# A change to a kernel

A Trainium2 kernel in raw Bass. Each change is traced through the code before it is run; then its result is given, and at the end why.

## The inputs

The reference program's inputs, by name, type and shape:

~~~text
L0_attn_x: float32 [2, 1024, 128]
L0_attn_w_qkv: float32 [128, 384]
L0_attn_w_out: float32 [128, 128]
L0_attn_head_scales: float32 [8]
L0_ffn_norm1_w: float32 [128]
L0_ffn_norm2_w: float32 [128]
L0_ffn_Wq: float32 [128, 128]
L0_ffn_Wdkv: float32 [64, 128]
L0_ffn_Wuk: float32 [128, 64]
L0_ffn_Wuv: float32 [128, 64]
L0_ffn_Wo: float32 [128, 128]
L0_ffn_ln_g: float32 [64]
L0_ffn_ln_b: float32 [64]
L0_ffn_gate_w: float32 [4, 128]
L0_ffn_gate_b: float32 [4]
L0_ffn_W1: float32 [4, 512, 128]
L0_ffn_b1: float32 [4, 512]
L0_ffn_W2: float32 [4, 128, 512]
L0_ffn_b2: float32 [4, 128]
~~~

## The kernel

This version passes the check below. Parts that the changes do not touch are left out, as marked.

~~~python
import struct
from contextlib import ExitStack
import numpy as np
import concourse.bass as bass
from concourse.bass import IndirectOffsetOnAxis
from concourse import mybir
F32 = mybir.dt.float32
BF16 = mybir.dt.bfloat16
I32 = mybir.dt.int32
ALU = mybir.AluOpType
ACT = mybir.ActivationFunctionType
AX_X = mybir.AxisListType.X
P = 128
B, T, C = 2, 1024, 128
NT = B * T // P
TB = T // P
NB = B * T // 512
HG = 4
VW = 32
E, HID = 4, 512
HC = HID // P
LAT = 64
SLOTS = 3
# ... lines 24 to 34 left out
        self.groups = B * self.gb
        self.gw = HG * hd
        self.kprod = len(products) * hd
PRODUCTS = [(0, 0), (0, 1), (1, 0), (1, 1), (0, 2), (2, 0)]
ATT = [Attention(0, 16, PRODUCTS, 16 ** -0.5), Attention(1, 8, PRODUCTS, 8 ** -0.5)]
HALF = P // 2
MAXIMA = 3
# ... lines 42 to 44 left out
HALVED = range(ATT[0].groups + 1)
SORTED = [(0, (0, 1))]
DENSE = [(b, i) for b in range(B) for i in range(2) if not any(b == sb and i in si for sb, si in SORTED)]
def tokens_of(s):
    b, blocks = SORTED[s]
    return [TB * b + 4 * i + t for i in blocks for t in range(4)]
# ... lines 51 to 64 left out
END = [max(s for s in range(NS) if STEPS[s][0] == qb) for qb in range(T // 512)]
# ... lines 66 to 71 left out
UNITS = exp_units()
NU = len(UNITS)
LAST_UNIT = [max(v for v in range(NU) if UNITS[v][0] == s) for s in range(NS)]
# ... lines 75 to 91 left out
MOST = {"scores": 2, "row maxima": 2, "turns": 2, "side": 3}
# ... lines 93 to 97 left out
def attention():
    out = []
    total = HG * sum(st[3] for st in STEPS)
    for F in range(NF):
        passed, done = 0, {}
        for v, (st, _, nh) in enumerate(UNITS):
            out.append((F + passed / total, ("scores", F, v)))
            passed += 2 * nh * STEPS[st][3]
            done[st] = F + passed / total
        for st in range(NS):
            if STEPS[st][4]:
                out.append((done[st], ("mask", F, st)))
            out.append((done[st], ("pv", F, st)))
            if st in END:
                q = END.index(st)
                out += [(done[st], ("evac", F, q)), (done[st], ("turn", F, q))]
    return out
MAX_AHEAD, MAX_LENGTH = 1.2, 0.9
def maxima_steps():
    out = []
    for F in range(NF):
        first = F - (MAX_AHEAD if F else 1.0)
        for u in range(NX):
            out.append((first + MAX_LENGTH * u / NX, ("max", F, u)))
        for q in ((0, 1) if F == 0 else (2,)):
            pos = first + MAX_LENGTH * (NX0 / NX if (F, q) == (0, 0) else 1)
            out += [(pos, (kind, F, q)) for kind in ("combine", "turnmax", "rows")]
# ... lines 125 to 157 left out
def by_rows(s):
    n, J = len(tokens_of(s)), rows_of_tiles(s)
    out = [("rank", s), ("places", s)] + [("scatter", s, t) for t in range(n)]
# ... lines 161 to 164 left out
    out += [("collect", s, t) for t in range(n)]
    return out + [("collected", SORTED[s][0], i) for i in SORTED[s][1]]
READER = {"rank": "places", "row_turn": "row_feat", "tile_hidden": "tile_relu", "tile_out": "tile_sum", "feed": "feat", "y": "residual", "latent": "lat_copy", "lat_turn": "lat_feat", "v_proj": "v_out",
          "gate": "pick", "hidden": "relu", "expert": "pick_up"}
def spread(steps, first, last):
# ... lines 170 to 175 stand in the diff
        out.extend((pos, stream, s) for pos, s in steps)
    for b in range(B):
        for i in range(2):
            add(("first", b, i), spread(before_first(b, i), *FIRST[b][i]))
            add(("before", b, i), spread(between(b, i), *BETWEEN[b][i]))
            add(("after", b, i), spread(ready(b, i), *READY[b][i]))
            if (b, i) in DENSE:
                add("result", spread(experts(b, i), *EXPERTS[b][i]))
            add("result", spread(results(b, i), *RESULTS[b][i]))
    for s in range(len(SORTED)):
# ... lines 186 to 192 stand in the diff
    add("once", [(F - 2, ("ones", F)) for F in range(ATT[0].groups, ATT[0].groups + SLOTS)])
    return out
FIRST = [[(-2.0, -1.5), (-1.6, -1.1)], [(-0.5, 0.0), (-0.1, 0.4)]]
BETWEEN = [[(1.2, 1.21), (2.0, 2.01)], [(3.4, 4.9), (4.1, 5.6)]]
READY = [[(7.4, 7.9), (8.1, 8.4)], [(11.4, 11.6), (12.1, 12.2)]]
# ... lines 198 to 200 left out
OWN_LANE = {"evac": "out of banks", "turn": "out of banks", "combine": "row maxima", "turnmax": "row maxima",
            "rows": "row maxima", "proj": "projections", "rotate": "projections", "rotated": "projections",
            "v_proj": "values", "v_out": "values"}
OWN_LANE |= {kind: kind for kind in (
    "scatter", "sorted", "row_turn", "row_feat", "bring", "tile_hidden", "tile_relu", "tile_out", "tile_sum", "tile_store",
    "collect", "rank_made", "hidden", "relu", "expert", "pick_up", "x1", "x12", "scores", "pv", "mask", "copy_v", "quiet",
                                     "pads", "ones", "halves", "weights", "moe_weights", "b2_parts", "partners")}
def lane(stream, step):
    kind = step[0]
    if kind in ("max", "load"):
        return step[:4] if kind == "load" else step[:2]
# ... lines 212 to 216 left out
PE, DVE, ACTE, POOL, SP = "pe", "dve", "act", "pool", "sp"
HOP = 0.07
AFTER_ISSUE = {PE: 0.17, DVE: 0.0, ACTE: 0.0, POOL: 0.0, SP: 2.2}
URGENT = 0.6
FEED, BACKLOG = 0.2, 2.0
SP_IDLE = 5.0
COSTS = {"rank": (PE, 0.7), "places": (DVE, 2.8), "scatter": (POOL, 1.27), "sorted": (SP, 0.4),
         "bring": (POOL, 1.1), "row_turn": (PE, 0.2), "row_feat": (ACTE, 0.3), "tile_hidden": (PE, 1.3), "tile_relu": (ACTE, 1.2), "tile_out": (PE, 1.4),
# ... lines 225 to 231 stand in the diff
         "hat": (POOL, 1.3), "x12": (POOL, 1.3), "gate": (PE, 0.95), "pick": (DVE, 2.1), "hidden": (PE, 1.0),
         "relu": (ACTE, 0.6), "expert": (PE, 1.15), "pick_up": (DVE, 1.4), "layer_norm": (DVE, 1.4), "out": (SP, 0.5),
         "copy_v": (POOL, 0.66), "pads": (POOL, 3.6), "ones": (POOL, 4.0), "halves": (POOL, 1.7), "weights": (SP, 5.2), "moe_weights": (SP, 1.1),
         "partners": (POOL, 2.4), "quiet": (PE, 0.0)}
def costs(step):
    kind = step[0]
    if kind == "scores":
# ... lines 239 to 241 left out
        return [(PE, rounds * (cols / 2400 + 0.03)), (ACTE, 0.17 + 2 * cols / 1180)]
    if kind == "max":
# ... lines 244 to 246 left out
        return [(PE, rounds * ((masked + nh * w) / 2400 + 0.03)), (DVE, 0.15 + 2 * nh * w / 960)]
    if kind == "pv":
        return [(PE, 0.16 + 0.00165 * STEPS[step[2]][3])]
    if kind == "turn":
        return [(PE, 0.6), (DVE, 0.65)]
    if kind == "turnmax":
        return [(PE, 0.12), (DVE, 1.25)]
    if kind == "load":
        queue = POOL if step[1:3] == (0, 1) else SP
        return [(queue, 0.55 * len(PRODUCTS) if queue == POOL else 0.34 * len(PRODUCTS) * (1 + GROUPS[step[1]][0].n))]
    if kind == "b2_parts":
        return [(DVE, 3.0), (SP, 1.2)]
    if kind == "r1":
        return [(DVE, 0.7) if step[1] < 8 else (POOL, 1.17)]
    if kind == "lo":
        return [(DVE, 0.7) if step[1] < 4 else (POOL, 1.17)]
    if kind == "root" and step[4] == 0:
        return [(DVE, 0.4 if step[1] == "x1" else 0.2)]
    if kind == "root" and step[1] in ("x1", "latent"):
        return [(DVE, 0.95)]
    if kind == "expert" and step[4] == 0:
        return [(PE, 1.45)]
    return [COSTS[kind]]
START = {PE: 5.0, DVE: 6.5, ACTE: 1.0, POOL: 6.4, SP: 4.5}
# ... lines 271 to 274 left out
def needs(step):
    kind, *a = step
    last_group = lambda n, b: ATT[0].groups * n + ATT[n].gb * (b + 1) - 1
# ... lines 278 to 307 left out
        return [("v_proj", *a)] + [("copy_v", last_group(0, a[1]))] * a[0]
    if kind == "copy_v":
        at, g = GROUPS[a[0]]
        return [("v_out", at.n, g // at.gb, i) for i in range(2)] + [("pv", a[0] - VSLOTS, NS - 1)] * (a[0] >= VSLOTS)
    if kind == "load":
        F, k, half = a
        at, g = GROUPS[F]
        out = [("store", block_of(at.n, g // at.gb, k, i)) for i in ((half,), (half,), (0, 1))[half]]
        if F >= SLOTS:
            out.append(("scores", F - SLOTS, NU - 1))
        return out + [("ones", F)] * (at.n == 1 and F < ATT[0].groups + SLOTS)
    if kind == "ones":
        return [("scores", a[0] - SLOTS, NU - 1)]
    if kind == "max":
        F, u = a
        half = (u >= NX0) if F in HALVED else 2
        out = [("load", F, k, h) for k in range(2) for h in ((0, 1) if half is True else (int(half),))]
        return out + [("pads", F)] * (F < SLOTS) + [("halves",)] * (F == ATT[0].groups)
    if kind == "combine":
        return []
    if kind == "turnmax":
        return [("combine", *a)]
    if kind == "rows":
        return [("turnmax", *a)]
    if kind == "scores":
        F, v = a
        if F == 0:
            return [("rows", 0, int(UNITS[v][0] > END[0]))]
        return [("rows", F, 2)]
    if kind == "mask":
        return [("scores", a[0], LAST_UNIT[a[1]])]
    if kind == "pv":
        F, st = a
        out = [("mask", F, st) if STEPS[st][4] else ("scores", F, LAST_UNIT[st]), ("copy_v", F)]
        if st in [min(s for s in range(NS) if STEPS[s][0] == q) for q in range(2)]:
            before = (F, 0) if st > END[0] else (F - 1, 1)
            out += [("evac", *before)] * (before[0] >= 0)
        return out
    if kind == "evac":
        return [("pv", a[0], END[a[1]])]
    if kind == "turn":
        return [("evac", *a)]
# ... lines 350 to 405 left out
    if kind == "b2_parts":
        return [("weights",), ("store", 5), ("rows", 1, 2)]
    if kind == "partners":
        return [("weights",)]
    if kind == "weights":
        return [("rows", 0, 1)]
    if kind == "moe_weights":
        return [("rows", 2, 2)]
    if kind == "quiet":
        return [("turn", NF - 1, 1)]
    if kind == "rank_made":
        return [("rows", 1, 2)]
    if kind == "collected":
        return [("collect", sorted_set(*a), t) for t in range(len(tokens_of(sorted_set(*a))))] + [("x12", *a)]
# ... lines 420 to 424 left out
SORTED_KINDS = {"places", "scatter", "sorted", "row_turn", "row_feat", "bring", "tile_hidden", "tile_relu", "tile_out",
# ... lines 426 to 429 left out
    before = lambda what, k: [(what, s, j - k)] * (j >= k)
# ... lines 431 to 435 left out
        return [("places", s), ("lo", 15), ("moe_weights",)] + before("tile_hidden", 2)
# ... lines 437 to 468 left out
def order(wanted):
# ... lines 470 to 532 left out
    while any(lanes.values()):
        best = []
        for name, waiting in lanes.items():
# ... lines 536 to 538 left out
            if at is not None:
                best.append((at[0], waiting[0][0], name, 0, at[1]))
# ... lines 541 to 589 left out
def plan():
    nth, turn_of, seen = {}, {}, {}
    for s in SCHEDULE:
# ... lines 593 to 595 left out
        nth[s] = seen[kind]
        if kind == "feed" and s[1][:3] == "att":
            assert ("turn", ATT[0].groups * int(s[1][3]) + ATT[int(s[1][3])].gb * (s[2] + 1) - 1, s[3]) in nth, s
# ... lines 599 to 603 left out
def nth(*step):
    return NTH[step]
def build(nc, a, out):
    ctx = ExitStack()
    with ctx:
        def sb(name, shape, dt=F32):
            return ctx.enter_context(nc.sbuf_tensor(name, shape, dt))
        def sem(name):
            return ctx.enter_context(nc.semaphore(name))
# ... lines 613 to 635 left out
        cos = sb("cos", [P, T])
        sin = sb("sin", [P, T])
# ... lines 638 to 644 left out
        xn = sb("xn", [P, NT, C])
        feat = sb("feat", [P, B * T])
# ... lines 647 to 653 left out
        vall = sb("vall", [P, B * T])
# ... lines 655 to 666 left out
        qs = sb("qs", [P, SLOTS, HG * T], BF16)
        ks = sb("ks", [P, SLOTS, HG, T], BF16)
# ... lines 669 to 672 left out
        mparts = sb("mparts", [P, SLOTS, HG, TB, 2])
        nmax = sb("nmax", [P, SLOTS + 1, HG * TB])
        nrow = sb("nrow", [HG * TB, 2, P])
        nparts = sb("nparts", [HG * TB, SLOTS + 1, 3, P], BF16)
# ... lines 677 to 688 left out
        place = sb("place", [P, TB, E])
# ... lines 690 to 692 left out
        expert_of = sb("expert_of", [P, TB + E - 1], I32)
        scr = [[nc.dram_tensor(f"scr{n}{k}", [3, B, C, T], BF16, kind="Internal").ap() for k in "qk"]
# ... lines 695 to 697 left out
        done = {k: sem("done_" + k) for k in STEP_KINDS if k not in (
            "scores", "max", "store", "load", "rows", "out", "quiet", "weights", "moe_weights", "scatter", "sorted", "tile_store", "collect", "turn", "turnmax",
            "b2_parts", "combine")}
        x_in = [sem(f"x_in{n}") for n in range(NB)]
        wqkv_in, geo_in, w_in, cs_in, moe_in, b2_in = (
            sem(n) for n in ("wqkv_in", "geo_in", "w_in", "cs_in", "moe_in", "b2_in"))
        made, logs = sem("made"), sem("logs")
        order_made, rows_set = sem("order_made"), sem("rows_set")
        scattered, collected_in = sem("scattered"), [sem(f"collected_in{i}") for i in range(2)]
        sorted_in = [sem(f"sorted_in{p}") for p in range(-(-(TB + E - 1) // PIECES))]
        y_stored = [sem(f"y_stored{k}") for k in range(2)]
        dchain, gchain = sem("dchain"), sem("gchain")
        wk_made, b2_split, b2_moved = sem("wk_made"), sem("b2_split"), sem("b2_moved")
        scored, exped = sem("scored"), sem("exped")
        given, taken = sem("given"), sem("taken")
        combined = sem("combined")
        ns_hi, ns_mid, np_ready = sem("ns_hi"), sem("ns_mid"), sem("np_ready")
        rc_done = sem("rc_done")
        stored = [sem(f"stored{i}") for i in range(PARTS)]
        qk_in = [[sem(f"qk_in{i}{j}") for j in range(2)] for i in range(SLOTS)]
        k_first = [sem(f"k_first{j}") for j in range(2)]
        rows_first, rows_in, out_done = sem("rows_first"), sem("rows_in"), sem("out_done")
        block = ctx.enter_context(nc.Block())
        def queries(F, more, h, lo, n):
            at = GROUPS[F][0]
            if at.n == 0:
                first = HG * 512 * (lo // 512) + h * 512 + lo % 512
                return qs[0:P - MAXIMA + more, F % SLOTS, first:first + n]
            base, first = HALF * (h // 2), h % 2 * T + lo
            return qs[base:base + HALF - MAXIMA + more, F % SLOTS, first:first + n]
        def keys(F, more, h, lo, n):
            at = GROUPS[F][0]
            if at.n == 0:
                return ks[0:P - MAXIMA + more, F % SLOTS, h, lo:lo + n]
            base = HALF * (h // 2)
            return ks[base:base + HALF - MAXIMA + more, F % SLOTS, h % 2, lo:lo + n]
        def loaded(F, i):
# ... lines 735 to 741 stand in the diff
        def stored_value(M):
            return 16 * (M // PARTS + 1)
        def scores_at(F, v):
            s, _, nh = UNITS[v]
            first = BANK_OF["scores", F, v]
# ... lines 747 to 753 left out
        def by_group(at, b):
            return vall[:, b * T:(b + 1) * T].rearrange("p (g i w) -> p g i w", g=at.gb, i=TB)
        def root_rows(of, t):
            rows = {"x1": slice(0, 2), "result": slice(0, 1), "latent": slice(1, 2), "rms1": slice(1, 2)}[of]
            return (rstd[:, rows.start + k:rows.stop + k, t] for k in (0, 2, 4))
# ... lines 759 to 764 left out
        def columns(b, i):
            return slice(b * T + i * 512, b * T + i * 512 + 512)
        def load(queue, F, k, half):
            at, g = GROUPS[F]
            for i in ((half,), (half,), (0, 1))[half]:
                M = block_of(at.n, g // at.gb, k, i)
# ... lines 771 to 773 left out
            elif F >= SLOTS:
                queue.wait_ge(scored, (F - SLOTS + 1) * NU)
            cols = (slice(0, T // 2), slice(T // 2, T), slice(0, T))[half]
            for j, pair in enumerate(at.products):
                src = scr[at.n][k][pair[k]].rearrange("b c t -> (b c) t")[g * at.gw:(g + 1) * at.gw, cols]
                if at.n == 1:
                    for pair_of in range(2):
                        first = HALF * pair_of + j * at.hd
                        to = (qs, ks)[k][first:first + at.hd, F % SLOTS]
                        to = (to[:, 0:2 * T].rearrange("p (h t) -> p h t", h=2) if k == 0 else to[:, 0:2, :])[:, :, cols]
                        heads = src[pair_of * at.gw // 2:(pair_of + 1) * at.gw // 2, :]
                        queue.dma_start(to, heads.rearrange("(h d) t -> d h t", d=at.hd)).then_inc(qk_in[F % SLOTS][half % 2], 16)
                    continue
                part = slice(j * at.hd, (j + 1) * at.hd)
                if k == 1:
                    to = ks[part, F % SLOTS, :, cols]
                else:
                    to = qs[part, F % SLOTS, (slice(0, HG * 512), slice(HG * 512, HG * T), slice(0, HG * T))[half]]
                    to = to.rearrange("p (h t) -> p h t", h=HG)
                queue.dma_start(to, src.rearrange("(h d) t -> d h t", d=at.hd)).then_inc(
                    k_first[half] if (F, k) == (0, 1) else qk_in[F % SLOTS][half % 2], 16)
        @block.sync
        def _(sp):
            x_view = a["x"].rearrange("b (t p) c -> p (b t) c", p=P)
            for n in range(NB):
                sp.dma_start(x0[:, 4 * n:4 * n + 4, :], x_view[:, 4 * n:4 * n + 4, :]).then_inc(x_in[n], 16)
                if n == 0:
                    sp.dma_start(w_qkv[:, :], a["w_qkv"]).then_inc(wqkv_in, 16)
                    sp.dma_start(hs[:, :], a["hs"]).then_inc(geo_in, 16)
                    sp.dma_start(sign[:, :, :], a["sign"].rearrange("p (h j) -> p h j", j=3)).then_inc(geo_in, 16)
            def weights():
                for dst, src in [(w_out[:, :], "w_out"), (wq2[:, 0, :], "WqT"), (wdkv[:, :], "WdkvT"),
# ... lines 806 to 809 left out
                    sp.dma_start(dst, a[src]).then_inc(w_in, 16)
                sp.dma_start(b2, a["b2"]).then_inc(b2_in, 16)
                sp.dma_start(cos[:, :], a["cos"]).then_inc(cs_in, 16)
                sp.dma_start(sin[:, :], a["sin"]).then_inc(cs_in, 16)
            def moe_weights():
                for dst, src in [(w1[:, :], "W1T"), (w2[:, :, :], "W2T"), (b1[:, :], "b1T")]:
                    sp.dma_start(dst, a[src]).then_inc(moe_in, 16)
                sp.dma_start(numbers[:, :], a["numbers"]).then_inc(rows_set, 16)
                any_rows = a["x"].rearrange("b t c -> (b t) c")[0:P * (TB + E - 1), :]
                sp.dma_start(rows_in_order[:, :], any_rows).then_inc(rows_set, 16)
            def sorted_rows(s, p):
                j = slice(PIECES * p, min(PIECES * p + PIECES, rows_of_tiles(s)))
                sp.wait_ge(scattered, 16 * len(tokens_of(s)))
                if p == 0:
                    sp.wait_ge(done["lo"], nth("lo", 15))
                sp.dma_start(xs[:, j, :], rows_in_order.rearrange("(j p) c -> p j c", p=P)[:, j, :]).then_inc(sorted_in[p], 16)
            def tile_store(s, j):
                sp.wait_ge(done["tile_sum"], nth("tile_sum", s, j))
                sp.dma_start(rows_out[j * P:(j + 1) * P, :], tile_y[:, j % 2, :]).then_inc(y_stored[j % 2], 16)
            def move_b2():
                sp.wait_ge(b2_split, 3)
                for p in range(3):
                    sp.dma_start(b2p[p:p + 1, :], b2s[:, p, :]).then_inc(b2_moved, 16)
            def store(M):
                n, b, k, i = split_block(M)
                sp.wait_ge(done["lo"], nth("lo", M))
                dst = scr[n][k][:, b, :, i * 512:(i + 1) * 512]
                sp.dma_start(dst.rearrange("a c t -> c a t"), parts[:, M % PARTS, :, :]).then_inc(stored[M % PARTS], 16)
            def rows(F, q):
                n, place, nth_split = maxima_of(F, q)
                sp.wait_ge(np_ready, nth_split)
                cols = (slice(0, HG * 512), slice(HG * 512, HG * T), slice(0, HG * T))[q]
# ... lines 842 to 851 stand in the diff
                        to = to.rearrange("a (c x) -> a c x", c=2)
                    sp.dma_start(to, src).then_inc(rows_in if q else rows_first, 16)
            o_view = out.rearrange("b (t p) c -> p (b t) c", p=P)
            for kind, *args in SCHEDULE:
                if kind == "store":
                    store(*args)
                elif kind == "load" and args[:2] != [0, 1]:
                    load(sp, *args)
                elif kind == "rows":
                    rows(*args)
# ... lines 862 to 871 left out
                elif kind == "out":
                    b, i = args
                    sp.wait_ge(done["layer_norm"], nth("layer_norm", 2, b, i))
                    sp.dma_start(tiles(o_view, b, i), tiles(xn, b, i)).then_inc(out_done, 16)
            sp.wait_ge(out_done, 16 * NB)
        @block.gpsimd
        def _(pool):
# ... lines 879 to 899 left out
            def halves_of(slot, part, n):
                return (ks[part, slot, :, :].rearrange("p h t -> p (h t)")[:, 0:n].bitcast(F32),
                        qs[part, slot, 0:n].bitcast(F32))
            def pads(slot):
                pool.wait_ge(*before)
                keys32, queries32 = halves_of(slot, slice(96, P), HG * T)
# ... lines 906 to 908 left out
            def halves():
# ... lines 910 to 913 left out
                for first, base in ((0, HALF), (HALF, 0)):
                    part = slice(first, first + HALF)
# ... lines 916 to 920 left out
            def partners():
                pool.wait_ge(w_in, 16 * 12)
                half = ATT[1].hd // 2
                for w in (wq2, wuk):
                    own = w[:, 0, :].rearrange("p (h d) -> p h d", d=2 * half)
                    pair = w[:, 1, :].rearrange("p (h d) -> p h d", d=2 * half)
                    pool.tensor_scalar(pair[:, :, 0:half], own[:, :, half:2 * half], -1.0, None, ALU.mult).then_inc(done["partners"], 1)
                    pool.tensor_copy(pair[:, :, half:2 * half], own[:, :, 0:half]).then_inc(done["partners"], 1)
            def ones(F):
                pool.wait_ge(scored, (F - SLOTS + 1) * NU)
                pool.wait_ge(*before)
                for first in (32, HALF + 32):
                    keys32, queries32 = halves_of(F % SLOTS, slice(first, first + 32), 2 * T)
# ... lines 934 to 945 left out
            def mask(F, s):
                p = pr[:, s % PSLOTS, :, 0:P]
                pool.wait_ge(exped, nth("scores", F, LAST_UNIT[s]))
                pool.affine_select(out=p, in_=p, compare_op=ALU.is_ge, fill=0.0, base=0,
                                   pattern=[[0, HG], [1, P]], channel_multiplier=-1).then_inc(done["mask"], 1)
# ... lines 951 to 955 left out
                pool.memset(first_tile[:, :], 0.0).then_inc(order_made, 1)
                pool.wait_ge(order_made, 4)
                pool.affine_select(out=below[:, :], in_=below[:, :], compare_op=ALU.is_ge, fill=0.0,
                                   base=-1, pattern=[[1, P]], channel_multiplier=-1).then_inc(done["rank_made"], 1)
            def scatter(s, t):
# ... lines 961 to 966 stand in the diff
                                        xn[:, tokens_of(s)[t], :], None).then_inc(scattered, 16)
            def bring(s, j):
                pool.wait_ge(done["places"], nth("places", s))
                pool.wait_ge(done["rotate"], nth("rotate", 15, 1))
                if j >= 2:
                    pool.wait_ge(done["tile_hidden"], nth("tile_hidden", s, j - 2))
                e = pool.value_load(expert_of[0:1, j:j + 1], min_val=0, max_val=E - 1)
                pool.tensor_copy(cos[:, j % 2 * HID:(j % 2 + 1) * HID], w1[:, bass.ds(e * HID, HID)]).then_inc(done["bring"], 1)
            def collect(s, t):
# ... lines 976 to 979 left out
                pool.indirect_dma_start(xn[:, tokens_of(s)[t], :], None, rows_out[:, :],
                                        IndirectOffsetOnAxis(ap=place_of[:, t:t + 1], axis=0)).then_inc(collected_in[t // 4], 16)
            for step in SCHEDULE:
                kind, *args = step
                if kind == "load" and args[:2] == [0, 1]:
                    load(pool, *args)
# ... lines 986 to 1008 left out
                elif kind == "mask":
                    mask(*args)
                elif kind == "rotated":
                    M, = args
# ... lines 1013 to 1015 left out
                    pool.tensor_tensor(rope[:, 2, :], rope[:, 0, :], rope[:, 1, :], ALU.add).then_inc(done["rotated"], 1)
                elif kind == "r1" and args[0] >= 8:
                    M, = args
# ... lines 1019 to 1022 left out
                elif kind == "lo" and args[0] >= 4:
                    M, = args
# ... lines 1025 to 1029 left out
                elif kind == "x1":
                    b, i = args
                    pool.wait_ge(done["root"], nth("root", "x1", b, (i,), 1))
                    for t in range(TB * b + 4 * i, TB * b + 4 * i + 4):
                        last = pool.tensor_scalar(x1[:, t, :], xn[:, t, :], mv[:, t, 0:1], rstd[:, 2, t:t + 1],
                                                  ALU.subtract, ALU.mult)
                    last.then_inc(done["x1"], 1)
                elif kind == "hat":
# ... lines 1038 to 1041 left out
                    pool.tensor_tensor(tiles(xn, b, i), tiles(x0, b, i),
                                       rstd[:, 3, t0:t0 + 4].unsqueeze(2).broadcast_to([P, 4, C]),
                                       ALU.mult).then_inc(done["hat"], 1)
                elif kind == "x12":
                    b, i = args
                    pool.wait_ge(done["hat"], nth("hat", b, i))
                    pool.tensor_tensor(tiles(x0, b, i), tiles(x0, b, i), tiles(x1, b, i), ALU.add).then_inc(done["x12"], 1)
# ... lines 1049 to 1052 left out
        def _(pe):
            def wait_bank(*step):
                for reader in FREED_BY.get(step, ()):
                    if reader[0] == "scores":
# ... lines 1057 to 1061 left out
            def maxima(F, u):
# ... lines 1063 to 1066 left out
                if u == MAX_ORDER[F][NX0] and F in HALVED:
                    pe.wait_ge(qk_in[F % SLOTS][1], loaded(F, 1))
                    if F == 0:
                        pe.wait_ge(k_first[1], 16 * len(ATT[0].products))
                if u == MAX_ORDER[F][0]:
                    if ("pads", F) in NTH:
                        pe.wait_ge(done["pads"], 2 * nth("pads", F))
                    pe.wait_ge(qk_in[F % SLOTS][0], loaded(F, 0))
                    if F == 0:
                        pe.wait_ge(k_first[0], 16 * len(ATT[0].products))
                    if F == ATT[0].groups:
# ... lines 1078 to 1099 left out
            def scores(F, v):
                st, h0, nh = UNITS[v]
                qb, j, lo, n, _ = STEPS[st]
                wait_bank("scores", F, v)
                if F == 0 and UNITS[v] == (END[0] + 1, 0, 1):
                    pe.wait_ge(rows_in, 48)
                if v == 0:
                    if F:
                        pe.wait_ge(rows_in, rows_value(F))
# ... lines 1109 to 1117 left out
            def weigh(F, st):
# ... lines 1119 to 1122 left out
                if j == 4 * qb and (F or qb):
                    pe.wait_ge(done["evac"], nth("evac", F, qb) - 1)
                pe.wait_ge(exped, nth("scores", F, LAST_UNIT[st]))
                if diagonal:
                    pe.wait_ge(done["mask"], nth("mask", F, st))
# ... lines 1128 to 1132 left out
            def turn(F, q):
                pe.wait_ge(done["evac"], nth("evac", F, q))
# ... lines 1135 to 1139 left out
            def turn_max(F, q):
                n, place, nth_split = maxima_of(F, q)
                pe.wait_ge(combined, nth_split)
                wait_bank("turnmax", F, q)
                pe.transpose(turn_bank("turnmax", F, q)[0:n, 0:P], nmax[:, place, 0:n], ident[:, :]).then_inc(given, 1)
# ... lines 1145 to 1164 left out
            def project(M, half):
# ... lines 1166 to 1175 left out
                else:
                    pe.wait_ge(done["lat_feat"], nth("lat_feat", b, i))
                    weight, src = wuk[:, half, :], latT[:, i * 512:(i + 1) * 512]
                wait_bank("proj", M, half)
                pe.matmul(side("proj", M, half), weight, src, start=True, stop=True).then_inc(done["proj"], 1)
# ... lines 1181 to 1200 left out
            for step in SCHEDULE:
# ... lines 1202 to 1204 left out
                elif kind == "scores":
                    scores(*args)
# ... lines 1207 to 1254 left out
                elif kind == "rank":
                    s, = args
                    b, blocks = SORTED[s]
                    n = len(tokens_of(s))
# ... lines 1259 to 1273 left out
                elif kind == "tile_hidden":
# ... lines 1275 to 1277 left out
                    if j == 0:
                        pe.wait_ge(done["places"], nth("places", s))
                    pe.wait_ge(done["bring"], nth("bring", s, j))
                    for c in range(HC):
                        first = j % 2 * HID + c * P
                        last = pe.matmul(side(*step)[:, c * P:(c + 1) * P], cos[:, first:first + P], tile_x[:, j % 2, :],
                                         start=True, stop=True)
# ... lines 1285 to 1293 stand in the diff
                    for c in range(HC):
                        last = pe.matmul(side(*step)[:, 0:C], tile_hid[:, j % 2, c, :], flat[:, bass.ds(e * HID + c * C, C)],
                                         start=False, stop=c == HC - 1, skip_group_check=True)
                    last.then_inc(done["tile_out"], 1)
                elif kind == "quiet":
                    pe.wait_ge(exped, NF * NU)
                    pe.wait_ge(done["evac"], NF * 2)
                    pe.wait_ge(taken, len(TURN_OF))
        @block.scalar
        def _(act):
            act.preload_act_table_set("natural_log_exp_and_others")
            for step in SCHEDULE:
                kind, *args = step
                if kind == "scores":
# ... lines 1308 to 1311 left out
                    act.wait_ge(scored, nth("scores", F, v))
# ... lines 1313 to 1315 left out
                elif kind == "evac":
                    F, q = args
                    act.wait_ge(done["pv"], nth("pv", F, END[q]))
                    act.copy(ot[:, q, :], ps[:, PVB, :]).then_inc(done["evac"], 1)
# ... lines 1320 to 1328 left out
                elif kind == "hi":
                    M, = args
# ... lines 1331 to 1339 left out
                elif kind == "mid":
                    M, = args
                    act.wait_ge(done["r1"], nth("r1", M))
                    act.copy(parts[:, M % PARTS, 1, :], rest[:, M % 2, :]).then_inc(done["mid"], 1)
                elif kind == "v_out":
                    n, b, i = args
                    at = ATT[n]
                    act.wait_ge(done["v_proj"], nth("v_proj", n, b, i))
                    if n == 1:
                        F = ATT[0].gb * (b + 1) - 1
# ... lines 1350 to 1363 left out
                elif kind == "row_feat":
                    s, j = args
                    act.wait_ge(done["row_turn"], nth("row_turn", s, j))
                    if j >= 2:
                        act.wait_ge(done["tile_hidden"], nth("tile_hidden", s, j - 2))
                    act.activation(tile_x[:, j % 2, :], side("row_turn", s, j)[:, 0:P], ACT.Identity,
# ... lines 1370 to 1379 stand in the diff
                    last.then_inc(done["tile_relu"], 1)
                elif kind == "power":
                    of, b, blocks = args
                    t = slice(TB * b + 4 * blocks[0], TB * b + 4 * blocks[-1] + 4)
                    v, y, h = root_rows(of, t)
# ... lines 1385 to 1388 left out
                elif kind == "hat0":
                    b, i = args
                    act.wait_ge(done["root"], nth("root", "x1", b, (i,), 1))
                    for t in range(TB * b + 4 * i, TB * b + 4 * i + 4):
                        last = act.activation(x0[:, t, :], xn[:, t, :], ACT.Identity, scale=rstd[:, 3, t:t + 1],
# ... lines 1394 to 1420 left out
        def _(dve):
# ... lines 1422 to 1426 left out
            def combine(F, q):
                n, place, _ = maxima_of(F, q)
# ... lines 1429 to 1431 left out
                to = nmax[:, place, 0:n]
                if q == 2 and GROUPS[F][0].n == 0:
                    for half in range(2):
                        ins = dve.tensor_reduce(to[:, 16 * half:16 * half + 16].rearrange("p (h i) -> p h i", h=HG),
                                                mparts[:, F % SLOTS, :, 4 * half:4 * half + 4, :], AX_X, ALU.max, negate=True)
                    ins.then_inc(combined, 1)
                else:
                    dve.tensor_reduce(to.rearrange("p (h i) -> p h i", h=HG), mparts[:, F % SLOTS, :, tiles_of, :],
                                      AX_X, ALU.max, negate=True).then_inc(combined, 1)
            def split_max(F, q):
                n, place, nth_split = maxima_of(F, q)
                index = TURN_OF["turnmax", F, q]
                src, np = turn_bank("turnmax", F, q)[0:n, 0:P], nparts[0:n, place, :, :]
# ... lines 1445 to 1468 left out
            def inverse_root(of, b, blocks, part):
                t = slice(TB * b + 4 * blocks[0], TB * b + 4 * blocks[-1] + 4)
                v, y, h = root_rows(of, t)
                if part == 0:
                    if of == "rms1":
                        dve.wait_ge(done["square_sum"], nth("square_sum", b, blocks[-1]))
                        ins = dve.tensor_scalar(rstd[:, 1, t], rstd[:, 5, t], 1.0 / C, RMS_EPS, ALU.mult, ALU.add)
                    elif of == "latent":
                        dve.wait_ge(done["lat_moments"], nth("lat_moments", b, blocks[-1]))
                        ins = dve.tensor_scalar(rstd[:, 1, t], lat_mv[:, t, 1], 1.0, LN_EPS, ALU.mult, ALU.add)
                    else:
                        dve.wait_ge(done["moments"], nth("moments", 0 if of == "x1" else 2, b, blocks[-1]))
                        if of == "x1":
                            link(dve.tensor_scalar(rstd[:, 1, t], mv[:, t, 1], 1.0 + RMS_EPS, LN_EPS * RMS_EPS, ALU.mult, ALU.add))
                        ins = dve.tensor_scalar(rstd[:, 0, t], mv[:, t, 1], 1.0, LN_EPS, ALU.mult, ALU.add)
# ... lines 1484 to 1524 left out
            def places(s):
# ... lines 1526 to 1545 left out
                dve.tensor_copy(expert_of[:, 0:J], summed[:, 0:J]).then_inc(done["places"], 1)
# ... lines 1547 to 1556 left out
            dve.tensor_tensor(wk3, first3, geo[:, :, :], ALU.add).then_inc(wk_made, 1)
            for step in SCHEDULE:
# ... lines 1559 to 1575 left out
                elif kind == "r1" and args[0] < 8:
                    M, = args
# ... lines 1578 to 1582 left out
                elif kind == "lo" and args[0] < 4:
                    M, = args
# ... lines 1585 to 1587 left out
                elif kind == "residual":
# ... lines 1589 to 1593 left out
                    dve.tensor_tensor(tiles(to, b, i), tiles(x, b, i), side("y", n, b, i).rearrange("p (t c) -> p t c", c=C),
                                      ALU.add).then_inc(done["residual"], 1)
                elif kind == "moments":
# ... lines 1597 to 1603 left out
                    moments(lambda t: xn[:, t, :], mv, range(t0, t0 + 4)).then_inc(done["moments"], 1)
# ... lines 1605 to 1611 left out
                elif kind == "square_sum":
# ... lines 1613 to 1615 left out
                    dve.tensor_reduce(rstd[:, 5, t0:t0 + 4], feat[:, columns(b, i)].rearrange("p (t c) -> p t c", c=C),
                                      AX_X, ALU.add).then_inc(done["square_sum"], 1)
# ... lines 1618 to 1624 left out
                elif kind == "rotate":
                    M, half = args
# ... lines 1627 to 1631 left out
                    dve.wait_ge(done["proj"], nth("proj", M, half))
# ... lines 1633 to 1647 left out
                elif kind == "collected":
                    b, i = args
                    dve.wait_ge(collected_in[i], 16 * 4)
                    dve.wait_ge(done["x12"], nth("x12", b, i))
                    dve.tensor_tensor(tiles(xn, b, i), tiles(xn, b, i), tiles(x0, b, i), ALU.add).then_inc(done["collected"], 1)
# ... lines 1653 to 1665 left out
def shape_constants():
    half = ATT[1].hd // 2
# ... lines 1668 to 1701 left out
~~~

## The check

Each version is built for the chip and then run in the instruction-level simulator with its race detector on. The run must end, and the outputs must be finite and agree with the reference within bounds. A version can fail by a data race, a semaphore race, a deadlock, NaN or inf, wrong values, a read of memory that it has not written, or a refusal by the build. The simulator fills memory that was never written with NaN and refuses most reads of bytes that still belong to an earlier tile.

## Change 1, to the kernel above

~~~diff
--- before.py
+++ after.py
@@ -170,6 +170,7 @@
     return [(first + (last - first) * k / len(steps), s) for k, s in enumerate(steps)]
 def halves_of_load(F):
     return (0, 1) if F in HALVED else (2,)
+LOADED_AHEAD = 1.9
 def wanted():
     out = [(pos, "attention", s) for pos, s in attention() + maxima_steps()]
     def add(stream, steps):
@@ -186,7 +187,7 @@
         add("rows", spread(by_rows(s), *BY_ROWS[s]))
     for F in range(NF):
         for half in halves_of_load(F):
-            add("loads", [(max(-1.05, F - 1.9) + 0.01 * half, ("load", F, k, half)) for k in range(2)])
+            add("loads", [(max(-1.05, F - LOADED_AHEAD) + 0.01 * half, ("load", F, k, half)) for k in range(2)])
     add("loads", [(F - 0.5, ("copy_v", F)) for F in range(NF)])
     add("once", [(0.05, ("weights",)), (1.1, ("b2_parts",)), (1.05, ("partners",)), (1.2, ("halves",)), (1.5, ("moe_weights",)), (1.3, ("rank_made",)),
                  (-1.99, ("pads", 0)), (-1.98, ("pads", 1)), (-0.62, ("pads", 2)), (NF + 0.9, ("quiet",))])
@@ -225,7 +226,7 @@
          "tile_sum": (DVE, 0.35), "tile_store": (SP, 0.4), "collect": (POOL, 1.27), "collected": (DVE, 0.7), "rank_made": (POOL, 1.2),
          "feed": (PE, 0.58), "feat": (ACTE, 0.6), "proj": (PE, 0.87), "rotate": (DVE, 0.7), "rotated": (POOL, 1.27),
          "hi": (ACTE, 0.62), "mid": (ACTE, 0.63), "store": (SP, 0.42), "v_proj": (PE, 1.14), "v_out": (ACTE, 0.6),
-         "combine": (DVE, 0.3), "rows": (SP, 1.0), "mask": (POOL, 0.64), "evac": (ACTE, 0.6), "y": (PE, 1.14),
+         "combine": (DVE, 0.3), "rows": (SP, 1.6), "mask": (POOL, 0.64), "evac": (ACTE, 0.6), "y": (PE, 1.14),
          "residual": (DVE, 0.7), "moments": (DVE, 1.85), "root": (DVE, 0.63), "power": (ACTE, 0.55), "hat0": (ACTE, 1.2), "x1": (POOL, 1.7),
          "latent": (PE, 0.97), "lat_copy": (ACTE, 0.38), "lat_moments": (DVE, 1.55), "lat_norm": (ACTE, 1.1),
          "lat_turn": (PE, 0.58), "lat_feat": (ACTE, 0.6), "square": (ACTE, 0.62), "square_sum": (DVE, 0.7),
@@ -735,7 +736,7 @@
             return sum((16, 32, 64)[(G > 0) + (GROUPS[G][0].n == 1)] * len(PRODUCTS) for G in range(F % SLOTS, F + 1, SLOTS)
                        if i == 0 or G in HALVED)
         def rows_value(F):
-            return 48 * (F + 1) + 48 * max(0, F + 1 - ATT[0].groups)
+            return 48 * (F + 1)
         def maxima_of(F, q):
             cols, place = (HG * TB, F % SLOTS) if q == 2 else (HG * TB // 2, (SLOTS, 0)[q])
             return cols, place, F + 1 + (q > 0)
@@ -842,10 +843,8 @@
                 at = GROUPS[F][0]
                 for p in range(3):
                     if at.n == 1:
-                        for pair_of in range(2):
-                            row = HALF * (pair_of + 1) - MAXIMA + p
-                            sp.dma_start(qs[row:row + 1, F % SLOTS, 0:2 * T],
-                                         nparts[2 * TB * pair_of:2 * TB * (pair_of + 1), place, p, :]).then_inc(rows_in, 16)
+                        row = HALF - MAXIMA + p
+                        sp.dma_start(qs[row:row + HALF + 1:HALF, F % SLOTS, 0:2 * T], nparts[0:n, place, p, :]).then_inc(rows_in, 16)
                         continue
                     to, src = qs[P - MAXIMA + p:P - MAXIMA + p + 1, F % SLOTS, cols], nparts[0:n, place, p, :]
                     if q == 2:
@@ -961,6 +960,8 @@
                 if t == 0:
                     pool.wait_ge(rows_set, 32)
                     pool.wait_ge(done["places"], nth("places", s))
+                if t >= 2:
+                    pool.wait_ge(scattered, 16 * (t - 1))
                 b, blocks = SORTED[s]
                 pool.wait_ge(done["hat"], nth("hat", b, blocks[t // 4]))
                 pool.indirect_dma_start(rows_in_order[:, :], IndirectOffsetOnAxis(ap=place_of[:, t:t + 1], axis=0),
@@ -1285,9 +1286,9 @@
                     last.then_inc(done["tile_hidden"], 1)
                 elif kind == "tile_out":
                     s, j = args
+                    e = pe.value_load(expert_of[0:1, j:j + 1], min_val=0, max_val=E - 1)
                     pe.wait_ge(done["tile_relu"], nth("tile_relu", s, j))
                     wait_bank(*step)
-                    e = pe.value_load(expert_of[0:1, j:j + 1], min_val=0, max_val=E - 1)
                     pe.matmul(side(*step)[:, 0:C], ones3[0:3, :], b2p[0:3, bass.ds(e * C, C)], start=True, stop=False,
                               skip_group_check=True)
                     flat = w2[:, :, :].rearrange("p k c -> p (k c)")
@@ -1370,10 +1371,12 @@
                                    scale=norm_w[:, 1:2]).then_inc(done["row_feat"], 1)
                 elif kind == "tile_relu":
                     s, j = args
+                    if j == 0:
+                        act.wait_ge(done["places"], nth("places", s))
+                    e = act.value_load(expert_of[0:1, j:j + 1], min_val=0, max_val=E - 1)
                     act.wait_ge(done["tile_hidden"], nth("tile_hidden", s, j))
                     if j >= 2:
                         act.wait_ge(done["tile_out"], nth("tile_out", s, j - 2))
-                    e = act.value_load(expert_of[0:1, j:j + 1], min_val=0, max_val=E - 1)
                     for c in range(HC):
                         last = act.activation(tile_hid[:, j % 2, c, :], side("tile_hidden", s, j)[:, c * P:(c + 1) * P], ACT.Relu,
                                               bias=b1[:, bass.ds(e * HC + c, 1)])
~~~

### Trace

1. Hunks in order.
- `LOADED_AHEAD = 1.9` is added as a module constant.
- The `load` position uses that name instead of `1.9`.
- `COSTS["rows"]` goes from (SP, 1.0) to (SP, 1.6). It touches only what the planner works out.
- `rows_value` loses its second term. It is the threshold for `rows_in`.
- `rows` for `at.n == 1`: two DMAs per `p` become one, from `nparts[0:n, place, p, :]` to two partitions of `qs`, on `rows_in`.
- `scatter`: a new Pool wait on `scattered` from `t >= 2`.
- `tile_out`: PE's `value_load` of `expert_of` moves ahead of the `tile_relu` wait and `wait_bank`.
- `tile_relu`: a new ACT wait on `done["places"]` at `j == 0`, and the `value_load` moves ahead of two waits.

2. `LOADED_AHEAD`: is it defined before use, and is the value the same? It stands at module level before `wanted()`, and `F - LOADED_AHEAD` equals `F - 1.9`. The positions are unchanged.

3. The cost of `rows`: can a new order break a dependency? `needs` still holds `("rows", F, 2)` for `scores` and `("turnmax", *a)` for `rows`, and those lines do not read `COSTS`. Many thresholds come from `nth`, which `plan()` recomputes for the order chosen. The body of `order` is left out, so the exact new order cannot be formed. No printed line makes a wait depend on the old figure.

4. `rows_value`: does the count fit the increments? `(0, 0)` increments `rows_first`. `(0, 1)` makes three DMAs of 16 on `rows_in`, total 48, and `pe.wait_ge(rows_in, 48)` matches. For F = 1 of the first kind, `q = 2` adds 48, so 96 = 48 * 2. At F = `ATT[0].groups`, the first group with `at.n == 1`, the old code added 6 * 16 = 96, hence the second term. The new code adds 3 * 16 = 48. At the last F the total is 48 * NF = 48 * (F + 1). The threshold and the increments agree.

5. Can the increments of `rows(F + 1)` meet the wait for `rows(F)`? `rows(F + 1)` waits on `np_ready`, which follows PE's `turn_max(F + 1)`. Its planned position is about F + 1 - 1.2 + 0.9 = F + 0.7, while `scores(F, 0)`, which holds the `rows_in` wait, sits at F. On PE the wait is met before the transpose that releases the next rows. That chain separates the two groups, unless the planner moves `turnmax` by most of a group, which a 0.6 change of cost does not suggest.

6. The DMA itself. Does it hit the same bytes? `row = 64 - 3 + p` gives 61, 62, 63. The slice `row:row + 65:64` gives partitions {61, 125}, {62, 126}, {63, 127}, the rows of the old loop. The last stop is 128, inside `P`. The destination is [2, 2048]: 4096 elements. The source has n = HG * TB = 32 partitions by 128: 4096 elements. In flat order source partitions 0-15 fill the first row and 16-31 the second, which is `2 * TB * pair_of` to `2 * TB * (pair_of + 1)` of the old code. Both are bf16.

7. Is a partition step of 64 legal for a DMA? The Trainium skill's page "DMA: Bandwidth & Descriptors" warns of steps over partitions in a non-leading dim, since the partition is taken from dim 0. Here the step is in dim 0 and the inner dim stays in one partition. The dims 2 and 32 give k = 2 engines, which is slow, not wrong. The former [1, 2048] against [16, 128] shows that unequal shapes of equal count are accepted for one row; whether two strided rows are handled alike is the builder's matter and stays a small risk.

8. `tile_out`: who orders PE's earlier read of `expert_of`? The writer is DVE's `dve.tensor_copy(expert_of[:, 0:J], ...).then_inc(done["places"], 1)`. PE waits on `done["places"]` in `tile_hidden` at j = 0, and `tile_out(s, 0)` needs that step's result, so it comes later on PE. The same wait covers every j. `SORTED` has one entry, so `expert_of` is not written again. The matmuls still stand behind both waits.

9. `tile_relu`: ACT's `value_load` at j = 0 follows the new `act.wait_ge(done["places"], nth("places", s))`. For j = 1 and the last j the ACT stream has already passed it. The activation still stands behind the `tile_hidden` and `tile_out` waits. Since `places` needs no `tile_relu`, no cycle arises.

10. `scatter`: what does each wait see? `tokens_of(0)` has 8 entries, t = 0..7, and each DMA ends with `.then_inc(scattered, 16)`. Trips by hand:
- t = 0 and t = 1 issue with no wait on `scattered`. Up to 32 is outstanding.
- t = 2 waits for 16. Both DMA 0 and DMA 1 may be in flight.
- t = 4 waits for 48, with DMAs 0 to 3 issued, total 64.
- t = 7 waits for 96, with DMAs 0 to 6 issued, total 112.
Only counts that leave one DMA out are awaited. Does anything make the missing one the newest?

11. Queue order as closure: both DMAs go out from Pool. The Trainium skill's DMA page states that each engine posts its own +1 independently and that two DMAs in flight on one semaphore can fill each other's count; it asks for one semaphore per in-flight slot. At t = 2 the 16 can be DMA 0's increments, DMA 1's, or a mix of both. No wait between t = 0 and t = 1 separates them. Their other waits are on `rows_set`, `places` and `hat`, none of which follows a scatter. The suspicion stands: this wait can be met by different increments.

12. Is it harmless for data? The scatter reads `xn` and `place_of` and writes rows of `rows_in_order`. The consumer waits for `16 * len(tokens_of(s))` = 128, the full total. So values and memory order do not suffer. The ambiguity is in the semaphore alone. The other sets of DMAs split by stage, `collected_in[t // 4]`, `sorted_in[p]`, `y_stored[j % 2]` and `x_in[n]`, are awaited at totals of their own semaphore. The new wait alone takes a partial count with a later DMA outstanding.

13. Can the new wait hang? 16 * (t - 1) is always at most what scatters already issued on Pool deliver, so it ends.

14. Weighing. The row counts, the merged DMA and both moved `value_load`s close on the printed lines. The scatter wait at t = 2 is met first, occurs on every schedule, and lets either of two unordered DMAs satisfy it. The forecast is a report of a semaphore race on `scattered`. The remaining doubt is whether the detector treats increments of one Pool queue as ordered, in which case the version would pass; the strided two-row DMA is a lesser doubt.

Verdict before the run: it fails with a semaphore race (chance of passing: 31 in 100).

### Result

The version failed with a semaphore race.

~~~text
SemaphoreRace: Pool (I-994) waits for semaphore $168 scattered >= 16, which can be met by Pool (I-952) (incremented it to 16) and also by Pool (I-974) (incremented it to 32): on hardware the wait may pass after either.
~~~

## Trying a fix

Steps 10 and 11 found this fault: at `t == 2`, Pool's wait (I-994) asks `scattered` ($168) for 16 with scatters 0 and 1 outstanding, and I-952 or I-974 can supply it. A repair must await every scatter issued so far; doing so at even `t` keeps the bound of two.

~~~diff
--- before.py
+++ after.py
@@ -961,6 +961,6 @@
                     pool.wait_ge(rows_set, 32)
                     pool.wait_ge(done["places"], nth("places", s))
-                if t >= 2:
-                    pool.wait_ge(scattered, 16 * (t - 1))
+                if t >= 2 and t % 2 == 0:
+                    pool.wait_ge(scattered, 16 * t)
                 b, blocks = SORTED[s]
                 pool.wait_ge(done["hat"], nth("hat", b, blocks[t // 4]))
~~~

Before scatters 2, 4 and 6 the waits ask for 32, 64 and 96, exactly what the issued DMAs deliver, and every later increment follows the wait. Scatters 3, 5 and 7 add one companion each, so at most two are outstanding, and the total of 128 for SP stands. No semaphore is added and no cycle arises. What remains is a second fault the first may have hidden: the strided two-row DMA or the `rows_in` count under the new order. A pass is likely. Chance of passing: 80 in 100.

The patched version passed the check.

The run confirms that waits of 32, 64 and 96 clear the report; the version was not run on a chip. The patch cures the fault but adds order: trip 2 also awaits scatter 1, and likewise at 4 and 6, so each pair drains before the next starts. "A repair must await every scatter issued so far" is false: two semaphores chosen by `t % 2` would do too.

## Why change 1 failed

The message names two increments that can each meet the wait. An increment that a wait does not count is safe when it is ordered after the wait or after the increments counted; that of scatter 1 is ordered after neither. The Trainium skill's "DMA: Bandwidth & Descriptors" page agrees: two DMAs in flight on one semaphore fill each other's count. Before the change, the printed lines held no partial wait on `scattered`, just the full one in `sorted_rows`.

On a chip the early pass would let a third scatter go out before the first had landed. No buffer depends on this wait, and the reader `sorted_rows` still awaits 16 * 8 = 128, every increment. The printed code therefore shows no damage to data; only the intended limit on DMAs in flight is lost.

The trace in hindsight. The forecast was right. Steps 10 and 11 decided it, and step 12 rightly confined the harm to the count. Step 3 could not form the new order, since `order` is left out. Step 5 rested on planned positions, and step 9 on the unprinted needs of `places`. Step 12 also spoke of waits on `sorted_in`, `y_stored` and `x_in`, which are left out, so its claim that the new wait alone takes a partial count is not shown by the printed lines. The result settles the doubt of step 14: the checker does not take increments of two scatters from the Pool queue as ordered. The patched version still has the new cost of `rows`, the two-row `rows` DMA, the new `rows_value` and both moved `value_load`s, so the check accepts them together in the order planned with that cost.

To carry over. When a throttling wait is added to a stream of DMAs that share one semaphore, compare the awaited count with the total already issued: if a DMA that the count leaves out can be in flight at that wait, and was not itself issued after a wait on the DMAs counted, await the whole total, order that DMA after the counted ones, or give each in-flight slot its own semaphore.
